# A change to a kernel

A Trainium2 kernel in raw Bass. Each change is traced through the code before it is run; then its result is given, and at the end why.

## The inputs

The reference program's inputs, by name, type and shape:

~~~text
L0_attn_hidden_states: float32 [1, 1024, 512]
L0_attn_wq: float32 [512, 6144]
L0_attn_wkv: float32 [512, 8256]
L0_attn_wo: float32 [4096, 512]
L0_ffn_W_gate: float32 [512, 8]
L0_ffn_b_gate: float32 [8]
L0_ffn_W_e: float32 [8, 512, 512]
L0_ffn_b_e: float32 [8, 512]
L1_attn_in_proj_w: float32 [10304, 512]
L1_attn_conv_weight: float32 [6144, 4]
L1_attn_conv_bias: float32 [6144]
L1_attn_dt_bias: float32 [64]
L1_attn_A_log: float32 [64]
L1_attn_D: float32 [64]
L1_attn_norm_weight: float32 [4096]
L1_attn_out_proj_w: float32 [512, 4096]
L1_ffn_W_up: float32 [512, 512]
L1_ffn_gate_w: float32 [4, 512]
L1_ffn_expert_bias: float32 [4]
L1_ffn_lora_A: float32 [4, 8, 512]
L1_ffn_lora_B: float32 [4, 512, 8]
~~~

## The kernel

This version passes the check below. Parts that the changes do not touch are left out, as marked.

~~~python
import concourse.bass as bass
from concourse import mybir
from contextlib import ExitStack
F32 = mybir.dt.float32
F32R = mybir.dt.float32r
BF16 = mybir.dt.bfloat16
ALU = mybir.AluOpType
ACT = mybir.ActivationFunctionType
AX = mybir.AxisListType
P = 128
D = 512
S = 1024
T = S // P
C = D // P
HALF = 512
EPS = 1e-5
def build(nc, stages, hidden, wq, wkv, wo, w_gate, b_gate, w_e, b_e, in_proj_w, conv_weight, conv_bias,
          dt_bias, a_log, d_skip, norm_weight, out_proj_w, w_up, gate_w, expert_bias, lora_a, lora_b, out):
    whole = ExitStack()
    with whole:
        def sb(stack, name, shape, dtype=F32):
            return stack.enter_context(nc.sbuf_tensor(name, shape, dtype))
        def sem(stack, name):
            return stack.enter_context(nc.semaphore(name))
# ... lines 25 to 27 left out
        ident = sb(whole, "ident", [P, P])
        zero_col = sb(whole, "zero_col", [P, 1])
        ps = whole.enter_context(nc.psum_tensor("ps", [P, 8, HALF], F32))
# ... lines 31 to 36 left out
        with ExitStack() as st:
            x_loaded = sem(st, "x_loaded")
            ident_zeroed = sem(st, "ident_zeroed")
            with nc.Block() as block:
                @block.sync
                def _(sp):
# ... lines 43 to 46 left out
                def _(pool):
                    pool.memset(zero_col[:, :], 0.0)
                    pool.memset(ident[:, :], 0.0).then_inc(ident_zeroed, 1)
# ... lines 50 to 52 left out
        def inverse_root(dve, step, n0, r, root, v, tmp):
            dve.reciprocal(r, root).then_inc(step, 1)
            dve.wait_ge(step, n0 + 1)
            dve.tensor_tensor(tmp, r, r, ALU.mult).then_inc(step, 1)
            dve.wait_ge(step, n0 + 2)
            dve.tensor_tensor(tmp, tmp, v, ALU.mult).then_inc(step, 1)
            dve.wait_ge(step, n0 + 3)
            dve.tensor_scalar(tmp, tmp, -0.5, 1.5, ALU.mult, ALU.add).then_inc(step, 1)
            dve.wait_ge(step, n0 + 4)
            dve.tensor_tensor(r, r, tmp, ALU.mult).then_inc(step, 1)
        def layer_norm(tag):
            with ExitStack() as st:
# ... lines 65 to 79 left out
                with nc.Block() as block:
                    @block.vector
                    def _(dve):
# ... lines 83 to 92 left out
                        for t in range(T):
                            dve.tensor_scalar(xn[:, t, :], x_res[:, t, :], mean_var[:, t, 0:1],
                                              rstd[:, t:t + 1], ALU.subtract, ALU.mult).then_inc(xn_ready, 1)
                        for t in range(T):
                            dve.wait_ge(hi_done, t + 1)
                            cols = slice(t * P, (t + 1) * P)
                            dve.tensor_tensor(xnT_lo[:, :, cols],
                                              ps[:, t % banks, :].rearrange("p (c n) -> p c n", c=C),
                                              xnT_hi[:, :, cols].bitcast(F32), ALU.subtract).then_inc(lo_done, 1)
                    @block.tensor
                    def _(pe):
                        for t in range(T):
# ... lines 105 to 107 left out
                            for c in range(C):
                                last = pe.transpose(ps[:, t % banks, c * P:(c + 1) * P],
                                                    xn[:, t, c * P:(c + 1) * P], ident[:, :])
                            last.then_inc(turned, 1)
                    @block.scalar
                    def _(act):
                        act.wait_ge(var_ready, 1)
                        act.activation(root[:, :], var[:, :], ACT.Sqrt).then_inc(root_ready, 1)
                        for t in range(T):
                            act.wait_ge(turned, t + 1)
                            act.activation(xnT_hi[:, :, t * P:(t + 1) * P],
                                           ps[:, t % banks, :].rearrange("p (c n) -> p c n", c=C),
                                           ACT.Copy).then_inc(hi_done, 1)
        def rank_mask(dve, step, n0, logits, mask, gt, eq, before, E, K, scale):
            shape = [P, T, E, E]
            rival = logits.rearrange("p (t j) -> p t j", j=E).unsqueeze(2).to_broadcast(shape)
            own = logits.rearrange("p (t e) -> p t e", e=E).unsqueeze(3).to_broadcast(shape)
            v = [a.rearrange("p (t e j) -> p t e j", e=E, j=E) for a in (gt, eq)]
            for k, ins in enumerate((
                lambda: dve.tensor_tensor(v[0], rival, own, ALU.is_gt),
                lambda: dve.tensor_tensor(v[1], rival, own, ALU.is_equal),
                lambda: dve.tensor_tensor(v[1], v[1], before.unsqueeze(1).to_broadcast(shape), ALU.mult),
                lambda: dve.tensor_tensor(v[0], v[0], v[1], ALU.add),
                lambda: dve.tensor_reduce(mask, v[0].rearrange("p t e j -> p (t e) j"), AX.X, ALU.add),
                lambda: dve.tensor_scalar(mask, mask, K - 0.5, scale, ALU.is_lt, ALU.mult),
# ... lines 133 to 136 left out
        def experts_ffn(tag):
            E, K, SCALE, RING = 8, 2, 0.25, 4
            with ExitStack() as st:
# ... lines 140 to 154 left out
                before = sb(st, f"before{tag}", [P, E, E])
# ... lines 156 to 173 left out
                with nc.Block() as block:
                    @block.sync
                    def _(sp):
# ... lines 177 to 186 left out
                    def _(pool):
                        pool.sem_inc(w_split, 2)
                        pool.memset(before[:, :, :], 1.0).then_inc(pool_step, 1)
# ... lines 190 to 192 left out
                        pool.affine_select(out=before[:, :, :], in_=before[:, :, :], compare_op=ALU.is_gt, fill=0.0,
# ... lines 194 to 198 left out
                        with pool.Fori(0, E // 2) as i:
                            for k in range(2):
                                pool.wait_ge(w_loaded[k], (i + 1) * 16)
                                pool.wait_ge(y_ready, i * 2 * T + (k + 1) * T)
                                pool.tensor_tensor(w_hi[k][:, :, :], w_raw[:, k, :, :],
                                                   zero_col[:, :].unsqueeze(2).to_broadcast([P, C, D]), ALU.add).then_inc(hi_step, 1)
                                pool.wait_ge(hi_step, i * 2 + (k + 1))
                                pool.tensor_tensor(w_lo[k][:, :, :], w_raw[:, k, :, :], w_hi[k][:, :, :].bitcast(F32),
                                                   ALU.subtract).then_inc(w_split, 1)
                    @block.tensor
                    def _(pe):
                        pe.sem_inc(y_ready, 2 * T)
                        pe.wait_ge(dve_step, 2)
                        for h in range(2):
                            for c in range(C):
                                rhs = xn_cols(c, h * HALF, (h + 1) * HALF)
# ... lines 215 to 217 left out
                        for t in range(T):
                            last = pe.transpose(ps[:, 2, t * E:(t + 1) * E], logitsT[:, t * P:(t + 1) * P],
                                                ident[0:E, 0:E])
# ... lines 221 to 223 left out
                        with pe.Fori(0, E // 2) as i:
                            for k in range(2):
                                pe.wait_ge(w_split, i * 2 + (k + 3))
                                for t in range(T):
                                    n = k * T + t
                                    bank = ps[:, 4 + n % RING, :]
                                    pe.wait_ge(relu_done, i * 2 * T + (n + 1))
                                    for c in range(C):
                                        mm3(pe, bank, xn_cols(c, t * P, (t + 1) * P),
                                            (w_hi[k][:, c, :], w_lo[k][:, c, :]), c == 0, False)
                                    pe.matmul(bank, ones_two[:, :],
# ... lines 235 to 237 left out
                    def _(act):
                        act.sem_inc(relu_done, RING)
                        act.wait_ge(logitsT_ready, 1)
                        act.activation(logitsT[:, :].rearrange("e (h n) -> e h n", h=2), ps[0:E, 0:2, :], ACT.Copy)\
                           .then_inc(logitsT_copied, 1)
                        act.wait_ge(mask_ready, 1)
                        with act.Fori(0, E // 2) as i:
                            for k in range(2):
                                for t in range(T):
# ... lines 247 to 249 left out
                                    act.activation(relu[:, n % 2, :], ps[:, 4 + n % RING, :], ACT.Relu,
# ... lines 251 to 253 left out
                    def _(dve):
                        dve.sem_inc(added, 2)
# ... lines 256 to 258 left out
                        dve.tensor_tensor(g_lo[:, :, :], g_raw[:, :, :], g_hi[:, :, :].bitcast(F32), ALU.subtract)\
# ... lines 260 to 263 left out
                        dve.scalar_tensor_tensor(b_two[:, :, :], b_hi[:, :, :].bitcast(F32), row_neg[:, 0:1],
                                                 b_raw[:, :, :], ALU.mult, ALU.add).then_inc(dve_step, 1)
                        dve.wait_ge(logits_turned, 1)
                        dve.tensor_tensor(logits[:, :].rearrange("p (t e) -> p t e", e=E),
                                          ps[:, 2, 0:T * E].rearrange("p (t e) -> p t e", e=E),
                                          g_bias[:, :].unsqueeze(1).to_broadcast([P, T, E]), ALU.add)\
                           .then_inc(dve_step, 1)
                        n = rank_mask(dve, dve_step, 5, logits[:, :], mask[:, :], gt[:, :], eq[:, :],
                                      before[:, :, :], E, K, SCALE)
                        dve.wait_ge(dve_step, n)
                        dve.sem_inc(mask_ready, 1)
                        with dve.Fori(0, E // 2) as i:
                            for k in range(2):
                                for t in range(T):
                                    n = k * T + t
                                    dve.wait_ge(relu_done, i * 2 * T + (n + 1 + RING))
                                    dve.tensor_tensor(x_res[:, t, :], x_res[:, t, :], relu[:, n % 2, :], ALU.add)\
                                       .then_inc(added, 1)
        def attention(tag):
            H, DN, DQ, HP = 32, 128, 192, 2
            TURNS = H // HP
            SCALE = DQ ** -0.5
            RING = 4
            with ExitStack() as st:
                raw = {k: sb(st, f"a_raw_{k}", [P, 2 * D]) for k in ("q", "k", "v", "o")}
                w = {k: [sb(st, f"a_w{part}_{k}", [P, 2 * D], F32R) for part in ("hi", "lo")] for k in ("q", "k", "v", "o")}
                cols4 = "p (c n) -> p c n"
                wq2, wk2, wv2 = [[a[:, :].rearrange(cols4, c=C) for a in w[k]] for k in ("q", "k", "v")]
                wo2 = [a[:, :].rearrange("p (h n) -> p h n", h=HP) for a in w["o"]]
                qT = [sb(st, f"qT_{part}", [P, HP, S], F32R) for part in ("hi", "lo")]
                kT = [sb(st, f"kT_{part}", [P, HP, S], F32R) for part in ("hi", "lo")]
                V = [sb(st, f"V_{part}", [P, T, HP * DN], F32R) for part in ("hi", "lo")]
                prob = sb(st, "prob", [P, 2, S])
                PT = [sb(st, f"PT_{part}", [P, T, HALF], F32R) for part in ("hi", "lo")]
                oT = [sb(st, f"oT_{part}", [P, HP, S], F32R) for part in ("hi", "lo")]
# ... lines 299 to 305 stand in the diff
                raw_loaded = {k: sem(st, f"a_loaded_{k}") for k in "qkvo"}
                split_done = {k: sem(st, f"a_split_{k}") for k in "qkvo"}
                hi_step = sem(st, "a_hi_step")
                pool_step = sem(st, "a_pool_step")
                consts = sem(st, "a_consts")
                zeroed = sem(st, "a_pt_zeroed")
                bank_full = sem(st, "a_bank_full")
                hi_done = sem(st, "a_hi_done")
                bank_free = sem(st, "a_bank_free")
                scores_full = sem(st, "scores_full")
                shift_ready = sem(st, "shift_ready")
# ... lines 317 to 352 stand in the diff
                        return [(0, n)]
                    return [(0, HALF), (HALF, max(n, HALF + 256))]
                def split_views(step):
                    kind = step[0]
                    if kind == "qk":
                        _, hh, m, h = step
                        dst = qT if m == "q" else kT
                        return (lambda b: b[:, :]), [a[:, hh, h * HALF:(h + 1) * HALF] for a in dst]
# ... lines 361 to 373 stand in the diff
                        sp.wait_ge(consts, 1)
                        wq_v = wq.rearrange("(c p) (h e) -> p c h e", p=P, e=DQ)
                        wk_v = wkv[:, 0:H * DN].rearrange("(c p) (h e) -> p c h e", p=P, e=DN)
                        wv_v = wkv[:, H * DN:2 * H * DN].rearrange("(c p) (h e) -> p c h e", p=P, e=DN)
                        wo_v = wo.rearrange("(h p) n -> p h n", p=DN)
                        with sp.Fori(0, TURNS) as i:
                            for key, src in (("q", wq_v), ("k", wk_v), ("v", wv_v)):
                                sp.wait_ge(split_done[key], i + 1)
                                dst = raw[key][:, :].rearrange("p (c h e) -> p c h e", c=C, h=HP)
                                for c in range(C):
                                    sp.dma_start(dst[:, c], src[:, c, bass.ds(i * HP, HP), 0:DN]).then_inc(raw_loaded[key], 16)
                            sp.wait_ge(split_done["o"], i + 1)
                            sp.dma_start(raw["o"][:, :].rearrange("p (h n) -> p h n", h=HP),
                                         wo_v[:, bass.ds(i * HP, HP), :]).then_inc(raw_loaded["o"], 16)
                    @block.gpsimd
                    def _(pool):
                        for key in "qkvo":
                            pool.sem_inc(split_done[key], 1)
                        pool.memset(later_f[:, :], 0.0).then_inc(pool_step, 1)
                        pool.tensor_copy(ident_bf[:, :], ident[:, :]).then_inc(consts, 1)
# ... lines 394 to 398 left out
                        last_use = {"q": use_of(("qk", 1, "q", 1)), "k": use_of(("qk", 1, "k", 1)),
                                    "v": use_of(("v", 3)), "o": use_of(("wo", T - 1))}
                        with pool.Fori(0, TURNS) as i:
                            for n, key in enumerate("qkvo"):
                                pool.wait_ge(raw_loaded[key], (i + 1) * (16 if key == "o" else 16 * C))
                                pool.wait_ge(bank_full, i * USES + (last_use[key] + 1))
                                hi, lo = w[key]
                                pool.tensor_tensor(hi[:, :], raw[key][:, :], zero_col[:, :].to_broadcast([P, 2 * D]), ALU.add).then_inc(hi_step, 1)
                                pool.wait_ge(hi_step, i * 4 + (n + 1))
                                pool.tensor_tensor(lo[:, :], raw[key][:, :], hi[:, :].bitcast(F32), ALU.subtract)\
                                    .then_inc(split_done[key], 1)
                    @block.tensor
                    def _(pe):
                        pe.sem_inc(bank_full, USES)
                        pe.wait_ge(consts, 2)
                        with pe.Fori(0, TURNS) as i:
                            use = 0
                            for step in steps:
                                kind = step[0]
                                if kind in ring_kinds:
                                    pe.wait_ge(bank_free, i * USES + (use + 1))
                                    bank = ps[:, 4 + use % RING, :]
                                    use += 1
                                if kind == "qk":
                                    _, hh, m, h = step
                                    if hh == 0 and h == 0:
                                        pe.wait_ge(split_done[m], i + 2)
                                    wt = wq2 if m == "q" else wk2
                                    for c in range(C):
                                        last = mm3(pe, bank, [a[:, c, hh * DN:(hh + 1) * DN] for a in wt],
                                                   xn_cols(c, h * HALF, (h + 1) * HALF), c == 0, c == C - 1)
                                elif kind == "v":
                                    if step[1] == 0:
                                        pe.wait_ge(split_done["v"], i + 2)
                                    for k in range(2):
                                        t = 2 * step[1] + k
                                        for c in range(C):
                                            last = mm3(pe, bank[:, k * 256:(k + 1) * 256], xn_cols(c, t * P, (t + 1) * P),
                                                       [a[:, c, :] for a in wv2], c == 0, c == C - 1)
                                elif kind == "s":
                                    u = step[1]
                                    hh, qt = units[u]
                                    pe.wait_ge(exp_done, i * N_UNITS + (u + 1))
                                    if qt == 0:
                                        pe.wait_ge(bank_free, i * USES + (use_of(("qk", hh, "k", 1)) + 1 + RING))
                                    sbank = ps[:, 2 * (u % 2):2 * (u % 2) + 2, :].rearrange("p b n -> p (b n)")
                                    q0 = qt * P
                                    for a, b in pieces(qt):
                                        mm3(pe, sbank[:, a:b], [x[:, hh, q0:q0 + P] for x in qT],
                                            [x[:, hh, a:b] for x in kT], True, False)
                                    last = pe.matmul(sbank[:, q0:q0 + P], ident_bf[:, :], later[:, :],
                                                     start=False, stop=True, skip_group_check=True)
                                    last.then_inc(scores_full, 1)
# ... lines 452 to 461 stand in the diff
                                    pe.wait_ge(bank_free, i * USES + (use_of(tail_step) + 1 + RING))
                                    if (hh, c) == (0, 0):
                                        pe.wait_ge(zeroed, 2)
                                    for k in range(4 * c + 4):
                                        q0 = max(0, k - 4 * c) * P
                                        if k == T - 1:
                                            q0 = 256
                                        last = mm3(pe, bank[:, q0:HALF], [x[:, k, hh * DN:(hh + 1) * DN] for x in V],
                                                   [x[:, k, q0:HALF] for x in PT], k == 0, k == 4 * c + 3)
                                elif kind == "wo":
# ... lines 472 to 478 stand in the diff
                                if kind in ring_kinds:
                                    last.then_inc(bank_full, 1)
                    @block.scalar
                    def _(act):
                        act.sem_inc(exp_done, 2)
                        act.sem_inc(hi_done, SPLITS)
                        with act.Fori(0, TURNS) as i:
# ... lines 486 to 492 stand in the diff
                                    prev = [s for s in steps if s[0] == "t" and s[1] == (u - 2) % N_UNITS][-1]
                                    turn_back = 1 if u < 2 else 0
                                    act.wait_ge(bank_full, i * USES + (use_of(prev) + 1 + (1 - turn_back) * USES))
                                    sbank = ps[:, 2 * (u % 2):2 * (u % 2) + 2, :].rearrange("p b n -> p (b n)")
                                    act.activation(prob[:, u % 2, 0:n], sbank[:, 0:n], ACT.Exp,
                                                   bias=shift[:, u % 2:u % 2 + 1], scale=SCALE,
                                                   accum_out=total[:, u % 2:u % 2 + 1]).then_inc(exp_done, 1)
# ... lines 500 to 506 stand in the diff
                                        _, u, k0, k1 = step
                                        hh, qt = units[u]
                                        if qt % 4 == 0 and k0 == 0:
                                            before = (hh, 0) if qt == 4 else (hh - 1, 1)
                                            if before[0] < 0:
                                                act.wait_ge(bank_full, i * USES + (use_of(("pv", HP - 1, 1)) + 1))
                                            else:
                                                act.wait_ge(bank_full, i * USES + (use_of(("pv", *before)) + 1 + USES))
                                    src, dst = split_views(step)
                                    act.activation(dst[0], src(bank), ACT.Copy).then_inc(hi_done, 1)
# ... lines 517 to 523 stand in the diff
                            use = split = 0
                            for step in steps:
                                kind = step[0]
                                if kind == "s":
                                    u = step[1]
                                    n = (units[u][1] + 1) * P
                                    dve.wait_ge(scores_full, i * N_UNITS + (u + 1))
                                    sbank = ps[:, 2 * (u % 2):2 * (u % 2) + 2, :].rearrange("p b n -> p (b n)")
                                    dve.tensor_reduce(top[:, u % 2:u % 2 + 1], sbank[:, 0:n], AX.X, ALU.max)\
                                       .then_inc(top_found, 1)
# ... lines 534 to 547 stand in the diff
                                    if kind == "wo":
# ... lines 549 to 555 stand in the diff
                                        dve.tensor_tensor(dst[1], src(bank), dst[0].bitcast(F32), ALU.subtract)\
                                           .then_inc(bank_free, 1)
        def lora_ffn(tag):
            E, R, SCALE = 4, 8, 1.0
            ER = E * R
            GA = E + ER
            RING = 4
            with ExitStack() as st:
                up_nat = sb(st, f"up_nat{tag}", [P, C, D])
                ga_nat = sb(st, f"ga_nat{tag}", [GA, D])
                lb_nat = sb(st, f"lb_nat{tag}", [P, C, E, R])
                e_bias = sb(st, f"e_bias{tag}", [P, E])
# ... lines 568 to 575 left out
                before = sb(st, f"before{tag}", [P, E, E])
# ... lines 577 to 590 left out
                SPLITS = [u for u in uses if u[0] in ("ga", "lb", "up", "z")]
                bank_of = {u: ps[:, n % RING, :] for u, n in at.items()}
                def split_of(u):
                    b = bank_of[u]
                    kind, k = u
                    if kind == "ga":
                        return b[:, 0:C * GA].rearrange("p (c n) -> p c n", c=C), [a[:, :, :] for a in gaT]
                    if kind == "lb":
                        return b[0:ER, :], [a[:, :] for a in lbT]
                    if kind == "up":
                        return b, [a[:, k, :] for a in upT]
                    return b[0:ER, :], [a[:, k * HALF:(k + 1) * HALF] for a in zT]
                with nc.Block() as block:
                    @block.sync
                    def _(sp):
# ... lines 606 to 613 left out
                    def _(pool):
                        pool.memset(before[:, :, :], 1.0).then_inc(pool_step, 1)
                        pool.wait_ge(pool_step, 1)
                        pool.affine_select(out=before[:, :, :], in_=before[:, :, :], compare_op=ALU.is_gt, fill=0.0,
# ... lines 618 to 620 left out
                    def _(pe):
                        pe.wait_ge(loaded, 16 * 8)
                        for n, u in enumerate(uses):
                            kind, k = u
                            b = bank_of[u]
                            if n >= RING:
                                pe.wait_ge(free, n - RING + 1)
                            if kind == "ga":
                                for c in range(C):
                                    last = pe.transpose(b[:, c * GA:(c + 1) * GA], ga_nat[:, c * P:(c + 1) * P],
                                                        ident[0:GA, 0:GA])
                            elif kind == "lb":
                                for c in range(C):
                                    last = pe.transpose(b[0:ER, c * P:(c + 1) * P],
                                                        lb_nat[:, c, :, :].rearrange("p e r -> p (e r)"), ident[:, :])
                            elif kind == "up":
                                for o in range(C):
                                    last = pe.transpose(b[:, o * P:(o + 1) * P], up_nat[:, o, k * P:(k + 1) * P],
                                                        ident[:, :])
                            elif kind == "lzT":
                                pe.wait_ge(free, at[("ga", 0)] + 1)
                                for c in range(C):
                                    last = mm3(pe, b[0:GA, :], [a[:, c, :] for a in gaT],
                                               xn_cols(c, k * HALF, (k + 1) * HALF), c == 0, c == C - 1)
                            elif kind == "lz":
                                pe.wait_ge(free, at[("lzT", 1)] + 1)
                                for t in range(T):
                                    last = pe.transpose(b[:, t * GA:(t + 1) * GA], lzT[:, t * P:(t + 1) * P],
                                                        ident[0:GA, 0:GA])
                            elif kind == "z":
                                pe.wait_ge(z_ready, 1)
                                for t in range(4):
                                    last = pe.transpose(b[0:ER, t * P:(t + 1) * P], z[:, 4 * k + t, :], ident[:, :])
# ... lines 654 to 662 left out
                    def _(act):
                        for u in SPLITS:
                            act.wait_ge(full, at[u] + 1)
                            src, dst = split_of(u)
                            act.activation(dst[0], src, ACT.Copy).then_inc(hi_done, 1)
                    @block.vector
                    def _(dve):
                        for n, u in enumerate(uses):
                            kind, k = u
                            b = bank_of[u]
                            if u in SPLITS:
                                dve.wait_ge(hi_done, SPLITS.index(u) + 1)
                                src, dst = split_of(u)
                                dve.tensor_tensor(dst[1], src, dst[0].bitcast(F32), ALU.subtract).then_inc(free, 1)
                            elif kind == "lzT":
                                dve.wait_ge(full, n + 1)
                                dve.tensor_copy(lzT[:, k * HALF:(k + 1) * HALF], b[0:GA, :]).then_inc(free, 1)
                            elif kind == "lz":
# ... lines 681 to 685 left out
                                dve.tensor_tensor(logits[:, :].rearrange("p (t e) -> p t e", e=E), lz[:, :, 0:E],
                                                  e_bias[:, :].unsqueeze(1).to_broadcast([P, T, E]), ALU.add)\
                                   .then_inc(dve_step, 1)
                                dve.wait_ge(pool_step, 2)
                                m = rank_mask(dve, dve_step, 1, logits[:, :], mask[:, :], gt[:, :], eq[:, :],
                                              before[:, :, :], E, 1, SCALE)
                                dve.wait_ge(dve_step, m)
                                dve.tensor_tensor(z[:, :, :].rearrange("p t (e r) -> p t e r", r=R),
                                                  lz[:, :, E:GA].rearrange("p t (e r) -> p t e r", r=R),
                                                  mask[:, :].rearrange("p (t e) -> p t e", e=E).unsqueeze(3)
                                                  .to_broadcast([P, T, E, R]), ALU.mult).then_inc(z_ready, 1)
                            elif kind == "y":
                                dve.wait_ge(full, n + 1)
                                dve.scalar_tensor_tensor(x_res[:, k, :], b, 0.5, x_res[:, k, :], ALU.mult, ALU.add)\
                                   .then_inc(free, 1)
        class Tally:
            def __init__(self, semaphore, per_turn, unit=1):
                self.sem, self.per, self.unit = semaphore, per_turn, unit
            def start(self, eng):
                eng.sem_inc(self.sem, self.per * self.unit)
# ... lines 706 to 710 left out
        def mamba(tag):
            H, PD, N, G, K = 64, 64, 128, 8, 4
# ... lines 713 to 717 left out
            with ExitStack() as st:
# ... lines 719 to 721 left out
                through = sb(st, "through", [P, Q, H])
                to_end = sb(st, "to_end", [P, Q, H])
                upto = sb(st, "upto", [P, P])
                after = sb(st, "after", [P, P])
# ... lines 726 to 730 left out
                with ExitStack() as pre:
# ... lines 732 to 746 left out
                    with nc.Block() as block:
                        @block.sync
                        def _(sp):
# ... lines 750 to 761 left out
                        def _(pool):
# ... lines 763 to 771 left out
                        def _(pe):
                            pe.wait_ge(loaded, 16 * 8)
                            for c in range(C):
                                last = pe.transpose(ps[:, 0, c * H:(c + 1) * H], wdt_nat[:, c * P:(c + 1) * P],
                                                    ident[0:H, 0:H])
# ... lines 777 to 794 left out
                        def _(act):
# ... lines 796 to 810 left out
                        def _(dve):
                            dve.wait_ge(act_step, 1)
                            dve.tensor_tensor(wdtT[1][:, :, :], ps[:, 0, 0:C * H].rearrange("p (c n) -> p c n", c=C),
                                              wdtT[0][:, :, :].bitcast(F32), ALU.subtract).then_inc(dve_step, 1)
# ... lines 815 to 842 left out
                NATS, NB, RING = 14, 4, 4
# ... lines 844 to 855 left out
                E = sb(st, "decay", [P, 2, HG, P])
# ... lines 857 to 865 left out
                steps = [("nat", 0)]
# ... lines 867 to 912 left out
                scaled = Tally(sem(st, "m_scaled"), 2)
# ... lines 914 to 932 left out
                with nc.Block() as block:
                    @block.sync
                    def _(sp):
# ... lines 936 to 950 left out
                    def _(pe):
                        for x in tallies["pe"]:
                            x.start(pe)
                        with pe.Fori(0, G) as i:
                            for s in steps:
# ... lines 956 to 980 left out
                                elif kind == "g":
                                    cols = slice(k * P, (k + 1) * P)
# ... lines 983 to 993 left out
                                elif kind == "y":
# ... lines 995 to 998 left out
                                    for j in range(4):
                                        cols = b[:, j * P:(j + 1) * P]
# ... lines 1001 to 1021 left out
                    def _(act):
                        for x in tallies["act"]:
                            x.start(act)
                        with act.Fori(0, G) as i:
                            for s in steps:
# ... lines 1027 to 1041 left out
                                elif kind == "proj":
                                    j, h = k - 4, s[2]
                                    ct = i * 4 + j if j < 4 else i + (I // P + (j - 4) * G)
                                    cols = slice(h * HALF, (h + 1) * HALF)
# ... lines 1046 to 1069 left out
                                elif kind == "ss":
# ... lines 1071 to 1080 left out
                                    scaled.wait(act, i, k)
# ... lines 1082 to 1084 left out
                    def _(pool):
# ... lines 1086 to 1112 left out
                    def _(dve):
# ... lines 1114 to 1182 left out
        steps = [("f0a", experts_ffn), ("at0", attention), ("f0b", experts_ffn),
# ... lines 1184 to 1187 left out
        with ExitStack() as st:
            stored = sem(st, "out_stored")
            with nc.Block() as block:
                @block.sync
                def _(sp):
# ... lines 1193 to 1199 left out
def kernel(**inputs):
# ... lines 1201 to 1206 left out
    for name in _INS:
        a = _np.ascontiguousarray(inputs[name])
        arrays[f"in_{name}_dram"] = a
        args.append(nc.dram_tensor(f"in_{name}_dram", a.shape, _mybir.dt.from_np(a.dtype), kind="ExternalInput").ap())
# ... lines 1211 to 1214 left out
~~~

## The check

Each version is built for the chip and then run in the instruction-level simulator with its race detector on. The run must end, and the outputs must be finite and agree with the reference within bounds. A version can fail by a data race, a semaphore race, a deadlock, NaN or inf, wrong values, a read of memory that it has not written, or a refusal by the build. The simulator fills memory that was never written with NaN and refuses most reads of bytes that still belong to an earlier tile.

## Change 1, to the kernel above

~~~diff
--- before.py
+++ after.py
@@ -299,7 +299,9 @@
                 top = sb(st, "row_top", [P, 2])
                 shift = sb(st, "row_shift", [P, 2])
                 total = sb(st, "row_total", [P, 2])
-                share = sb(st, "row_share", [P, 2])
+                share = sb(st, "row_share", [P, 4])
+                share_row = sb(st, "share_row", [P, HALF])
+                o_norm = sb(st, "o_norm", [P, HALF])
                 ident_bf = sb(st, "ident_bf", [P, P], BF16)
                 later_f = sb(st, "later_f", [P, P])
                 later = sb(st, "later_keys", [P, P], BF16)
@@ -317,36 +319,37 @@
                 top_found = sem(st, "top_found")
                 exp_done = sem(st, "exp_done")
                 share_found = sem(st, "share_found")
-                scaled = sem(st, "prob_scaled")
-                steps = [("qk", 0, m, h) for m in "qk" for h in range(2)]
-                steps += [("s", 0), ("v", 0), ("n", 0)]
-                steps += [("qk", 1, m, h) for m in "qk" for h in range(2)] + [("v", k) for k in range(1, 4)]
+                o_scaled = sem(st, "o_scaled")
+                o_hi_done = sem(st, "o_hi_done")
+                o_lo_done = sem(st, "o_lo_done")
                 units = [(hh, qt) for hh in range(HP) for qt in range(T)]
                 N_UNITS = len(units)
-                pending = None
+                head0 = [("qk", 0, m, h) for m in "qk" for h in range(2)]
+                head1 = [("qk", 1, m, h) for m in "qk" for h in range(2)]
+                beside = {0: [("v", 1)], 1: [("v", 2)], 2: [("v", 3)], 3: [], 4: head1[0:1], 5: head1[1:3], 6: head1[3:]}
+                steps = head0 + [("v", 0), ("s", 0), ("e", 0), ("s", 1), ("e", 1)]
+                pending = []
                 for u, (hh, qt) in enumerate(units):
-                    if u + 1 < N_UNITS:
-                        steps.append(("s", u + 1))
+                    steps += beside.get(u, [])
+                    if u + 2 < N_UNITS:
+                        steps.append(("s", u + 2))
                     for k0 in range(0, qt + 1, 4):
                         steps.append(("t", u, k0, min(k0 + 4, qt + 1)))
-                    if u + 1 < N_UNITS:
-                        steps.append(("n", u + 1))
-                    if pending:
-                        steps.append(pending)
-                        pending = None
+                    if u + 2 < N_UNITS:
+                        steps.append(("e", u + 2))
+                    steps += pending
+                    pending = []
                     if qt % 4 == 3:
-                        pending = ("pv", hh, qt // 4)
-                steps.append(pending)
-                steps += [("wo", t) for t in range(T)]
-                ring_kinds = ("qk", "v", "t", "pv", "wo")
+                        pending = [("sh", hh, qt // 4), ("pv", hh, qt // 4), ("ol", hh, qt // 4)]
+                steps += [("wo", t) for t in range(4)] + pending + [("wo", t) for t in range(4, T)]
+                ring_kinds = ("qk", "v", "t", "sh", "pv", "wo")
                 USES = sum(s[0] in ring_kinds for s in steps)
-                SPLITS = sum(s[0] in ("qk", "v", "t", "pv") for s in steps)
+                SPLITS = sum(s[0] in ("qk", "v", "t") for s in steps)
                 assert USES % RING == 0
                 def use_of(step):
                     return [s for s in steps if s[0] in ring_kinds].index(step)
                 def split_of(step):
-                    return [s for s in steps if s[0] in ring_kinds and s[0] != "wo"].index(step)
-                last_pv = {(hh, c): split_of(("pv", hh, c)) for hh in range(HP) for c in range(2)}
+                    return [s for s in steps if s[0] in ("qk", "v", "t")].index(step)
                 def pieces(qt):
                     n = max((qt + 1) * P, 256)
                     if n <= HALF:
@@ -361,13 +364,10 @@
                     if kind == "v":
                         k = step[1]
                         return (lambda b: b[:, :].rearrange("p (t n) -> p t n", t=2)), [a[:, 2 * k:2 * k + 2, :] for a in V]
-                    if kind == "t":
-                        _, u, k0, k1 = step
-                        q0 = (units[u][1] % 4) * P
-                        return (lambda b: b[:, 0:(k1 - k0) * P].rearrange("p (k n) -> p k n", n=P)), \
-                            [a[:, k0:k1, q0:q0 + P] for a in PT]
-                    _, hh, c = step
-                    return (lambda b: b[:, :]), [a[:, hh, c * HALF:(c + 1) * HALF] for a in oT]
+                    _, u, k0, k1 = step
+                    q0 = (units[u][1] % 4) * P
+                    return (lambda b: b[:, 0:(k1 - k0) * P].rearrange("p (k n) -> p k n", n=P)), \
+                        [a[:, k0:k1, q0:q0 + P] for a in PT]
                 with nc.Block() as block:
                     @block.sync
                     def _(sp):
@@ -452,10 +452,16 @@
                                 elif kind == "t":
                                     _, u, k0, k1 = step
                                     if k0 == 0:
-                                        pe.wait_ge(scaled, i * N_UNITS + (u + 1 + 2))
+                                        pe.wait_ge(exp_done, i * N_UNITS + (u + 1 + 2))
                                     for k in range(k0, k1):
                                         last = pe.transpose(bank[:, (k - k0) * P:(k - k0 + 1) * P],
                                                             prob[:, u % 2, k * P:(k + 1) * P], ident[:, :])
+                                elif kind == "sh":
+                                    _, hh, c = step
+                                    pe.wait_ge(share_found, i * N_UNITS + (8 * hh + 4 * c + 4))
+                                    for m in range(4):
+                                        last = pe.transpose(bank[:, m * P:(m + 1) * P],
+                                                            share[:, m:m + 1].to_broadcast([P, P]), ident[:, :])
                                 elif kind == "pv":
                                     _, hh, c = step
                                     tail_step = [s for s in steps if s[0] == "t" and units[s[1]] == (hh, 4 * c + 3)][-1]
@@ -472,7 +478,8 @@
                                     t = step[1]
                                     if t == 0:
                                         pe.wait_ge(split_done["o"], i + 2)
-                                        pe.wait_ge(bank_free, i * USES + (use_of(("pv", HP - 1, 1)) + 1 + RING))
+                                    if t % 4 == 0:
+                                        pe.wait_ge(o_lo_done, i * 4 + (3 + t // 4))
                                     for hh in range(HP):
                                         last = mm3(pe, bank, [x[:, hh, t * P:(t + 1) * P] for x in oT],
                                                    [x[:, hh, :] for x in wo2], hh == 0, hh == HP - 1)
@@ -486,7 +493,7 @@
                             use = 0
                             for step in steps:
                                 kind = step[0]
-                                if kind == "s":
+                                if kind == "e":
                                     u = step[1]
                                     n = (units[u][1] + 1) * P
                                     act.wait_ge(shift_ready, i * N_UNITS + (u + 1))
@@ -500,7 +507,14 @@
                                 elif kind in ring_kinds:
                                     bank = ps[:, 4 + use % RING, :]
                                     use += 1
-                                    if kind == "wo":
+                                    if kind == "pv":
+                                        _, hh, c = step
+                                        act.wait_ge(o_scaled, i * 4 + (2 * hh + c + 1))
+                                        if (hh, c) in ((0, 0), (0, 1)):
+                                            act.wait_ge(bank_full, i * USES + (use_of(("wo", 4 * c + 3)) + 1))
+                                        act.activation(oT[0][:, hh, c * HALF:(c + 1) * HALF], o_norm[:, :], ACT.Copy)\
+                                           .then_inc(o_hi_done, 1)
+                                    if kind not in ("qk", "v", "t"):
                                         continue
                                     act.wait_ge(bank_full, i * USES + (use + USES))
                                     if kind == "t":
@@ -517,7 +531,6 @@
                     @block.vector
                     def _(dve):
                         dve.sem_inc(bank_free, RING)
-                        dve.sem_inc(scaled, 2)
                         for part in PT:
                             dve.memset(part[:, T - 1, 256:384].bitcast(F32), 0.0).then_inc(zeroed, 1)
                         with dve.Fori(0, TURNS) as i:
@@ -534,14 +547,12 @@
                                     dve.wait_ge(top_found, i * N_UNITS + (u + 1))
                                     dve.tensor_scalar(shift[:, u % 2:u % 2 + 1], top[:, u % 2:u % 2 + 1], -SCALE, None,
                                                       ALU.mult).then_inc(shift_ready, 1)
-                                elif kind == "n":
-                                    u = step[1]
-                                    n = (units[u][1] + 1) * P
-                                    dve.wait_ge(exp_done, i * N_UNITS + (u + 1 + 2))
-                                    dve.reciprocal(share[:, u % 2:u % 2 + 1], total[:, u % 2:u % 2 + 1]).then_inc(share_found, 1)
-                                    dve.wait_ge(share_found, i * N_UNITS + (u + 1))
-                                    dve.tensor_scalar(prob[:, u % 2, 0:n], prob[:, u % 2, 0:n], share[:, u % 2:u % 2 + 1],
-                                                      None, ALU.mult).then_inc(scaled, 1)
+                                elif kind == "ol":
+                                    _, hh, c = step
+                                    dve.wait_ge(o_hi_done, i * 4 + (2 * hh + c + 1))
+                                    cols = slice(c * HALF, (c + 1) * HALF)
+                                    dve.tensor_tensor(oT[1][:, hh, cols], o_norm[:, :], oT[0][:, hh, cols].bitcast(F32),
+                                                      ALU.subtract).then_inc(o_lo_done, 1)
                                 elif kind in ring_kinds:
                                     bank = ps[:, 4 + use % RING, :]
                                     use += 1
@@ -549,7 +560,24 @@
                                         t = step[1]
                                         dve.wait_ge(bank_full, i * USES + (use + USES))
                                         dve.tensor_tensor(x_res[:, t, :], x_res[:, t, :], bank, ALU.add).then_inc(bank_free, 1)
+                                    elif kind == "sh":
+                                        dve.wait_ge(bank_full, i * USES + (use + USES))
+                                        dve.tensor_copy(share_row[:, :], bank).then_inc(bank_free, 1)
+                                    elif kind == "pv":
+                                        _, hh, c = step
+                                        dve.wait_ge(bank_full, i * USES + (use + USES))
+                                        dve.wait_ge(bank_free, i * USES + (use_of(("sh", hh, c)) + 1 + RING))
+                                        dve.tensor_tensor(o_norm[:, :], bank, share_row[:, :], ALU.mult).then_inc(bank_free, 1)
                                     else:
+                                        if kind == "t" and step[2] == 0:
+                                            _, u, k0, k1 = step
+                                            dve.wait_ge(exp_done, i * N_UNITS + (u + 1 + 2))
+                                            if units[u][1] % 4 == 0:
+                                                before = [x for x in steps if x[0] == "sh" and 8 * x[1] + 4 * x[2] < u]
+                                                dve.wait_ge(bank_full, i * USES + (use_of(before[-1]) + 1 + USES) if before
+                                                            else i * USES + (use_of(("sh", HP - 1, 1)) + 1))
+                                            dve.reciprocal(share[:, units[u][1] % 4:units[u][1] % 4 + 1],
+                                                           total[:, u % 2:u % 2 + 1]).then_inc(share_found, 1)
                                         split += 1
                                         dve.wait_ge(hi_done, i * SPLITS + (split + SPLITS))
                                         src, dst = split_views(step)
~~~

### Trace

1. The hunks, in order.
- Buffers: `share` grows to [P, 4]; `share_row` and `o_norm` are new [P, 512] F32.
- Semaphores: `scaled` goes; `o_scaled`, `o_hi_done` and `o_lo_done` come.
- Steps: "n" goes; "e", "sh" and "ol" come; scores run two units ahead. `SPLITS` drops "pv"; `last_pv` goes.
- `split_views`: the "pv" case goes.
- PE: "t" waits on `exp_done`; "sh" transposes `share` into a ring bank; "wo" waits on `o_lo_done`.
- ACT: exp moves from "s" to "e"; "pv" copies `o_norm` to `oT[0]`.
- DVE: `scaled` priming goes; "n" goes; "ol" subtracts; "sh" copies a bank to `share_row`; "pv" multiplies into `o_norm`; the first "t" of a unit takes the reciprocal of `total`.

2. Ring count. "qk" 8, "v" 4, "t" 12 per head for 24, "sh" 4, "pv" 4, "wo" 8: `USES` = 52, and 52 % 4 = 0, so `assert USES % RING == 0` holds. `SPLITS` = 8 + 4 + 24 = 36. ACT and DVE split exactly those kinds, since ACT skips through `if kind not in ("qk", "v", "t")`. Closed.

3. Space, in bytes per partition. Attention: raw 16384, w 32768, qT 16384, kT 16384, V 16384, prob 8192, PT 32768, oT 16384, which is 155648. With x_res 16384 and the two xnT parts 32768 (sizes inferred from their indexing) the sum is 204800. `ident`, `zero_col`, `ident_bf`, `later_f` and `later` add about 1540, the new pair 4096, the small columns about 40: about 210476. The Trainium skill's SBUF page gives about 208 KiB usable, 212992. About 2500 bytes remain, though a few whole-kernel declarations are left out. No refusal is shown.

4. Operand legality of "sh". `share[:, m:m + 1].to_broadcast([P, P])` is a 128 by 128 read with step 0, in F32, into an F32 bank. The transpose gives out[p, q] = share[q, m], the row form that `share_row` needs against a bank with queries along the free dimension. Four transposes fill 512 columns. Closed as to shape and value.

5. Who writes `share` before "sh"? DVE writes column qt % 4 at each unit's first "t" and increments `share_found`. For (0, 0) PE waits for 0·16 + 4, for (0, 1) 8, for (1, 1) 16. Units 0 to 3 have run their first "t" by then. The next overwrite, at unit 4, waits for `bank_full` of the preceding "sh". Closed.

6. "wo" and "ol". The "ol" order is (0,0), (0,1), (1,0), (1,1), giving `o_lo_done` 1 to 4. For t = 0 PE needs 3, for t = 4 it needs 4. The last "ol" stands between `wo 3` and `wo 4` in `steps`, so the order itself has no cycle. Closed, provided "ol" can run.

7. First trips. The steps are four "qk", v0, s0, e0, s1, e1, then for u = 0: v1, s2, t0, e2. In old code `total[:, 0]` was read in "n", and the scaling followed by `scaled` let PE do "t"; `bank_full` of "t" then let ACT go on. That chain carried the DVE read to ACT. Removing "n" removes it. Question: what now holds e2 behind the read of `total[:, 0]`?

8. DVE in turn 0, in order: s2 (reduce, then `shift` incrementing `shift_ready` to 3), then t0: `dve.wait_ge(exp_done, i * N_UNITS + (u + 1 + 2))`, value 3, then `dve.reciprocal(share[:, 0:1], total[:, 0:1])`, incrementing `share_found`. The reciprocal comes after the increment of `shift_ready` to 3.

9. ACT at e2 writes `accum_out=total[:, 0:1]`, since 2 % 2 = 0. Its waits: `shift_ready` at 3, met by the instruction before the reciprocal; then `bank_full` for t0. PE's t0 needs `exp_done` ≥ 3 and `bank_free` ≥ 7, use 6. The priming is 4, so that is the release of uses 0 to 2. None of these follows the reciprocal. ACT's own t0 copy just before e2 waits only for `bank_full`; t0 is unit 0, so its extra branch waits for the previous turn's "pv", which is met by the priming 52 against 0·52 + use + 1.

10. Does `share_found` reach ACT by another path? Only PE waits for it, at "sh" of (0, 0). That step is issued after unit 4's transposes, long after e2. So the read of `total[:, 0]` by DVE and the write by ACT are unordered. Timing puts them close too: `shift_ready` reaching 3 can release e2 exactly when DVE goes on to the reciprocal. The same pairing repeats at t1 with e3 and onward.

11. `prob` at e2: PE reads `prob[:, 0]` in t0, and e2 waits for `bank_full` of t0. That part is ordered. Only `total` lost its guard.

12. "pv" on DVE. It waits for its bank and the `share_row` copy with `use_of(("sh", hh, c)) + 1 + RING`, then writes `o_norm` with `.then_inc(bank_free, 1)`. Question: who increments `o_scaled`? ACT has `act.wait_ge(o_scaled, i * 4 + (2 * hh + c + 1))`, value 1 for the first "pv". The DVE multiply increments `bank_free` only, there is no priming, and left-out lines are unchanged code that cannot hold the new name. The wait for 1 is never met.

13. Consequence: ACT stops at the first "pv", `o_hi_done` stays 0, DVE stops at "ol", and PE soon lacks free banks. The run cannot end. This lies after unit 4's transposes, while e2 to e6 have already issued.

14. Rank. Two faults are certain on every schedule: the unordered reuse of `total` (steps 8 to 10), reached at e2, and the wait for `o_scaled` (step 12), reached several units later. With the race detector on, the e2 write of `total` against the reciprocal's read should be met first. If the detector reports only at the end, or the build notices the unmet wait, the hang would be reported instead. The forecast is a data race on `total`, with a hang behind it.

Verdict before the run: it fails with a data race (chance of passing: 2 in 100).

### Result

The version failed with a data race.

~~~text
RaceCondition: Single-core race (core 0)
WRITE(row_total) without proper synchronization with prior op READ(row_total) which is DVE instruction #166, but this WRITE is only synchronized with DVE instructions through #165.
Prior Instruction I-2350 : DVE Reciprocal wait:S[a_bank_full]>=R[DVE_tmp_2347] out=[dt.float32@row_share_set:[[4, 128], [1, 1]]] in=[dt.float32@row_total_set:[[2, 128], [1, 1]]]  update:S[share_found]++1
Current Instruction I-2071 : ACT Activation wait:S[a_bank_full]>=R[Activation_tmp_2060] out=[dt.float32@prob_set:[[2048, 128], [1, 384]], dt.float32@row_total_set:[[2, 128], [1, 1]]] in=[dt.float32@ps_set:[[4096, 128], [1, 384]], dt.float32@row_shift_set:[[2, 128], [1, 1]], 0.07216878364870322, 0] func=ActivationFunctionType.Exp  update:S[exp_done]++1
~~~

## Trying a fix

Steps 8 to 10 found the reported race: the Activation I-2071 writes `row_total`, covered only through DVE #165, while the Reciprocal I-2350 is #166. Step 12 found the missing `o_scaled` increment. ACT needs a `share_found` wait; DVE needs a completion-ordered `o_scaled` increment beside `bank_free`.

~~~diff
--- before.py
+++ after.py
@@ -498,4 +498,6 @@
                                     n = (units[u][1] + 1) * P
                                     act.wait_ge(shift_ready, i * N_UNITS + (u + 1))
+                                    if u >= 2:
+                                        act.wait_ge(share_found, i * N_UNITS + (u - 1))
                                     prev = [s for s in steps if s[0] == "t" and s[1] == (u - 2) % N_UNITS][-1]
                                     turn_back = 1 if u < 2 else 0
@@ -569,4 +571,6 @@
                                         dve.wait_ge(bank_free, i * USES + (use_of(("sh", hh, c)) + 1 + RING))
                                         dve.tensor_tensor(o_norm[:, :], bank, share_row[:, :], ALU.mult).then_inc(bank_free, 1)
+                                        dve.wait_ge(bank_free, i * USES + (use + RING))
+                                        dve.sem_inc(o_scaled, 1)
                                     else:
                                         if kind == "t" and step[2] == 0:
~~~

Unit u waits for u - 1 reciprocals of its turn, so unit u - 2 has been read; units 0 and 1 follow the last turn's reciprocals through `shift_ready`. The multiply completes before `o_scaled` rises. The new ACT wait could close a cycle at unit 4, but PE reaches "sh" with the bank of unit 3 free, so none is seen. What remains is a value or ordering fault that the race hid. Chance of passing: 86 in 100.

The patched version passed the check.

The run confirms that the two hunks together pass; neither ran alone, and the patched version was not run on a chip. The patch cures both faults. It gives up some overlap: e2 and later exps wait for the reciprocal two units back. DVE also waits for its own "pv" multiply before it raises `o_scaled`.

## Why change 1 failed

A side column may be rewritten only behind its last read, so the exp that reuses a `total` column needs a wait that comes from the reciprocal or from a later instruction that completes only after it. In the kernel before change 1, "n" read `total` before the scaling that raised `scaled`; PE's "t" waited for `scaled`, and exp waited for that "t".

The second rule is that each wait needs an increment that can reach its count.

The overview page of the Trainium skill calls unsynced concurrent access a real hazard, so a chip could store a wrong share (not run).

The trace in hindsight. The forecast was right, and steps 8 to 10 decided it. The counts hold when recounted: `USES` 8 + 4 + 24 + 4 + 4 + 8 = 52, `SPLITS` 36, t0 is use 6, and the attention buffers take 155648 bytes.

The run starting settles step 3's space doubt, which rested on left-out declarations and inferred sizes, and it shows that the build accepts step 4's step-0 operand. The first run stopped before the unmet `o_scaled` wait of step 12, so that finding rests on the code. The patched version raises `o_scaled` and runs to the end, which also bears out step 6: "wo" and "ol" make no cycle once "ol" can run.

To carry over. When a change removes a block whose semaphore also ordered a small side buffer, or issues its writer further ahead, check for each reused column that the next writer's waits come from the last read or from an instruction that completes only after it, not the one just before it.
